# A change to a kernel

A Trainium2 kernel in raw Bass. Each change is traced through the code before it is run; then its result is given, and at the end why.

## The inputs

The reference program's inputs, by name, type and shape:

~~~text
x: float32 [1250, 512]
src: int32 [41250]
dst: int32 [41250]
L0_gnn_W1: float32 [512, 1024]
L0_gnn_att_src1: float32 [8, 128]
L0_gnn_att_dst1: float32 [8, 128]
L0_gnn_b1: float32 [1024]
L0_gnn_W2: float32 [1024, 512]
L0_gnn_att_src2: float32 [8, 64]
L0_gnn_att_dst2: float32 [8, 64]
L0_gnn_b2: float32 [512]
L1_gnn_Wq: float32 [2, 512, 512]
L1_gnn_bq: float32 [2, 512]
L1_gnn_Wk: float32 [2, 512, 512]
L1_gnn_Wv: float32 [2, 512, 512]
L1_gnn_Wo: float32 [2, 512, 512]
L1_gnn_bo: float32 [2, 512]
L1_gnn_W1: float32 [2, 256, 512]
L1_gnn_b1: float32 [2, 256]
L1_gnn_W2: float32 [2, 512, 256]
L1_gnn_b2: float32 [2, 512]
L1_gnn_g1: float32 [2, 512]
L1_gnn_beta1: float32 [2, 512]
L1_gnn_g2: float32 [2, 512]
L1_gnn_beta2: float32 [2, 512]
L1_gnn_ln_g: float32 [512]
L1_gnn_ln_b: float32 [512]
~~~

## The kernel

This version passes the check below. Parts that the changes do not touch are left out, as marked.

~~~python
import itertools
import math
from contextlib import ExitStack, contextmanager
import concourse.bass as bass
from concourse import mybir
ALU = mybir.AluOpType
ACT = mybir.ActivationFunctionType
AX_X = mybir.AxisListType.X
F32 = mybir.dt.float32
F32R = mybir.dt.float32r
F16 = mybir.dt.float16
BF16 = mybir.dt.bfloat16
I32 = mybir.dt.int32
BANK = 512
NEG_SLOPE = 0.2
EPS = 1e-5
TINY = 1e-16
# ... lines 18 to 30 left out
        self.item, self.slot, self.turn, self.total = item, slot, turn, total
# ... lines 32 to 60 left out
class Kernel:
    def __init__(self, nc, x, src):
        self.nc = nc
        self.N, self.D = x.shape
        self.P = divisor(self.N)
        self.T = self.N // self.P
# ... lines 67 to 69 left out
        self.ctx = ExitStack()
    def sb(self, name, shape, dt=F32):
        return self.ctx.enter_context(self.nc.sbuf_tensor(name, shape, dt))
# ... lines 73 to 87 left out
def stage_front(k, ends, x_cols, w, w_turned, atts, x_sb, gat, a_src_rows, log_rows):
    nc, P, T, N, E, H = k.nc, k.P, k.T, k.N, k.E, k.H
# ... lines 90 to 95 left out
    K, M = w.shape[0] // 128, w.shape[1]
    CH = M // H
    DST = 32
# ... lines 99 to 115 left out
    with k.stage("stage_front") as ctx:
        def sb(what, shape, dt=F32):
            return ctx.enter_context(nc.sbuf_tensor(f"{what}_fr", shape, dt))
# ... lines 119 to 139 left out
        att = sb("att", [CH, 2, H])
# ... lines 141 to 150 left out
        turned = [k.sem(f"turned{i}_fr") for i in range(2)]
# ... lines 152 to 195 left out
            def turn(g):
                t, at = g // per_tile, g % per_tile
                dsts = P // per_tile
                sp.wait_ge(group_saved, g + 1)
                sp.dma_start(k.log_counts[at * dsts:(at + 1) * dsts, t].rearrange("d (i j) -> d i j", j=W),
                             counts[:, t % 2, at]).then_inc(turned[t % 2], 16)
# ... lines 202 to 514 left out
    nc, P, T, N = k.nc, k.P, k.T, k.N
# ... lines 516 to 597 left out
    nc, P, T, N = k.nc, k.P, k.T, k.N
# ... lines 599 to 666 left out
class GatBuffers:
    def __init__(self, k, ctx, hidden):
        nc, P, T, N, D, H = k.nc, k.P, k.T, k.N, k.D, k.H
        self.nc, self.hidden = nc, hidden
        self.gap1 = ctx.enter_context(nc.sbuf_tensor("a_dst_gap1", [P, T, H], F32))
        self.spread = [nc.alloc_semaphore(f"a_spread{i}") for i in range(2)]
# ... lines 673 to 675 left out
        places = [nc.sbuf_base + (-nc.sbuf_base) % 32]
        for size in sizes:
            places.append(places[-1] + size)
        ctx.enter_context(nc.sbuf_tensor("gat_room", [128, sum(sizes) // 4], F32))
        self.HIDDEN, self.ROWS, self.PAIR = places[:3]
        self.EARLY = k.EARLY
        self.moments, self.inverse = k.early_moments, k.early_inverse
        self.h1 = self.at("h1", [128, 2, T, BANK], F32, self.HIDDEN)
        self.rows = self.at("rows1", [P, T, hidden], F32, self.ROWS)
        self.pair = self.at("a_pair", [128, 2, 2, N], F32, self.PAIR)
# ... lines 686 to 690 left out
    def at(self, name, shape, dt, place):
        return self.nc.alloc_sbuf_tensor_at(name, shape, dt, offset=place)
def stage_gat(k, gat, w2, bias1, atts, bias2, x, a_src_rows, log_rows, turned_w, next_w, next_source):
    nc, P, T, N, D, H = k.nc, k.P, k.T, k.N, k.D, k.H
# ... lines 695 to 697 left out
    PROBS, KEPT = 4, 3
    HALF = BANK // 2
    K = w2.shape[0] // 128
# ... lines 701 to 703 left out
    A = gat.EARLY
    LATER = PER + H * A
    NEXT_AT, TOP_AT, EXP_AT, ADD_AT, ROOT_AT = PER + 8, LATER + 11, LATER + 13, LATER + 20, LATER + 27
    COLUMNS = 16
# ... lines 708 to 711 left out
    CH = (gat.hidden // H, w2.shape[1] // H)
    with k.stage("stage_gat") as ctx:
        def sb(what, shape, dt=F32):
            return ctx.enter_context(nc.sbuf_tensor(f"{what}_gat", shape, dt))
# ... lines 716 to 719 left out
        probs = gat.at("probs_gat", [P, PROBS, N], F32, work)
        probs_t = gat.at("probs_t_gat", [P, KEPT, T, P], F32, work + 4 * PROBS * N)
# ... lines 722 to 737 left out
        neg_max, sums, sums_safe, inverse = (sb(what, [P, COLUMNS]) for what in ("neg_max", "sums", "sums_safe", "inverse"))
# ... lines 739 to 754 left out
        ramp_done, masked, exp_done, sum_safe, inverted, probs_turned, probs_saved, summed, final_done = (
# ... lines 756 to 778 left out
        def column(u):
            return slice(u % COLUMNS, u % COLUMNS + 1)
# ... lines 781 to 786 left out
        def turned(u):
            at = (u % 2) * 3 * BANK
            return k.psum[0:P, at:at + T // 2 * HALF].rearrange("p (b c) -> p b c", c=HALF)[:, :, 0:2 * P]
        def out_bank(u):
            at = (6 + u % 2) * BANK
            return k.psum[0:P, at:at + CH[u // PER]]
# ... lines 793 to 851 left out
        def _(pe):
            def turn(u):
                pe.wait_ge(exp_done, u + 1)
                if u >= 2:
                    pe.wait_ge(probs_saved, u - 1)
                for i in range(T):
                    block_t = pe.transpose(turned(u)[:, i // 2, (i % 2) * P:(i % 2 + 1) * P],
                                           probs[:, u % PROBS, i * P:(i + 1) * P], k.ident[0:P, 0:P])
                block_t.then_inc(probs_turned, 1)
            def weigh(u):
                _, head, _ = place(u)
                pe.wait_ge(probs_saved, u + 1)
                if u >= 2:
                    pe.wait_ge(final_done, u - 1)
                for i in range(T):
                    rows = gat.h1[0:P, head // 4, i, head % 4 * CH[0]:(head % 4 + 1) * CH[0]]
                    total = pe.matmul(out_bank(u), probs_t_slot(u)[:, i], rows, start=i == 0, stop=i == T - 1)
                total.then_inc(summed, 1)
            def weigh_pair(u):
                pair, head = pairs_before(u), place(u)[1]
# ... lines 872 to 874 left out
                for i in range(T):
                    for odd in range(2):
                        total = pe.matmul(cols_bank(pair)[odd * CH[1]:(odd + 1) * CH[1]],
# ... lines 878 to 880 left out
            def turn_back(u):
                pair = pairs_before(u)
                pe.wait_ge(out_copied, pair + 1)
                pe.transpose(back_bank(pair), out_cols[:, pair % 2], k.ident[0:WIDTH, 0:WIDTH]).then_inc(turned_back, 1)
            def turn_rows(t):
# ... lines 886 to 892 left out
                for c in range(K):
                    block_t = pe.transpose(x_bank(t, c), gat.rows[:, t, c * 128:(c + 1) * 128], k.ident[0:P, 0:P])
                block_t.then_inc(x_turned, 1)
            def project(t):
# ... lines 897 to 901 left out
                for c in range(K):
                    for i, (v, w) in enumerate(((x_high[t % 2], w_high), (x_high[t % 2], w_low), (x_low[t % 2], w_high))):
                        total = pe.matmul(h_bank(t), v[:, c], w[:, c], start=c == 0 and i == 0, stop=c == K - 1 and i == 2)
# ... lines 905 to 947 left out
        def _(act):
# ... lines 949 to 953 left out
            def save_turned(u):
                act.wait_ge(probs_turned, u + 1)
                if u == PER:
                    act.wait_ge(a_stored, 32)
                if PER > u >= KEPT:
                    act.wait_ge(summed, u - KEPT + 1)
                if u >= PER + KEPT2:
                    act.wait_ge(summed, PER + pairs_before(u - KEPT2) + 1)
                act.copy(probs_t_slot(u).rearrange("p (b c) n -> p b (c n)", c=2), turned(u)).then_inc(probs_saved, 1)
# ... lines 963 to 968 left out
            def copy_out(u):
                pair = pairs_before(u)
# ... lines 971 to 1025 left out
            def save_spread(j):
# ... lines 1027 to 1029 left out
                act.activation(gat.pair[0:P, 0, 1, a:b], spread_bank(j), ACT.Copy, scale=NEG_SLOPE).then_inc(spread_saved, 1)
# ... lines 1031 to 1082 left out
        def _(dve):
            def ramp(u):
# ... lines 1085 to 1097 left out
                dve.scalar_tensor_tensor(probs[:, u % PROBS], gat.pair[0:P, head % 2, 0], (gat.gap1, gap2)[layer][:, t, head:head + 1],
                                         gat.pair[0:P, head % 2, 1], ALU.add, ALU.max).then_inc(ramp_done, 1)
            def mask(u):
                t = place(u)[2]
                dve.wait_ge(ramp_done, u + 1)
                dve.tensor_tensor_reduce(probs[:, u % PROBS], probs[:, u % PROBS], k.log_counts[:, t],
                                         -1.0, -FLOOR, ALU.add, ALU.min, neg_max[:, column(u)]).then_inc(masked, 1)
            def safe(u):
                dve.wait_ge(exp_done, u + 1)
                dve.tensor_scalar(sums_safe[:, column(u)], sums[:, column(u)], TINY, None, ALU.add).then_inc(sum_safe, 1)
            def invert(u):
                dve.wait_ge(sum_safe, u + 1)
                dve.reciprocal(inverse[:, column(u)], sums_safe[:, column(u)]).then_inc(inverted, 1)
            def safe_pair(u):
                both = slice(u % COLUMNS, u % COLUMNS + 2)
                dve.wait_ge(exp_done, u + 2)
                dve.tensor_scalar(sums_safe[:, both], sums[:, both], TINY, None, ALU.add).then_inc(sum_safe, 2)
            def invert_pair(u):
                both = slice(u % COLUMNS, u % COLUMNS + 2)
                dve.wait_ge(sum_safe, u + 2)
                dve.reciprocal(inverse[:, both], sums_safe[:, both]).then_inc(inverted, 2)
# ... lines 1119 to 1163 left out
            def add_early(t):
                dve.scalar_tensor_tensor(gat.y[:, t], gat.g[:, t], early_shift[:, t:t + 1], gat.y[:, t], ALU.add, ALU.add
# ... lines 1166 to 1169 left out
            def spread_early():
# ... lines 1171 to 1174 left out
                dve.tensor_scalar(early_spread[:], gat.moments[:, :, 1], EPS, None, ALU.add).then_inc(spread_done, 1)
            def invert_early():
                dve.wait_ge(deviation_done, 1)
                dve.reciprocal(gat.inverse[:], early_deviation[:])
# ... lines 1179 to 1182 left out
            def weigh_atts(t):
                if t == 0:
                    dve.wait_ge(att_loaded, 32)
                    dve.wait_ge(bias_loaded, 32)
                    dve.wait_ge(summed, PER)
                dve.wait_ge(h_saved, t + 1)
                for i, (weighed, done) in enumerate(((src_weighed, src_done), (dst_weighed, dst_done))):
# ... lines 1190 to 1193 left out
                    dve.tensor_reduce(a_all[:, t, i], h_att[:, i].rearrange("p (h c) -> p h c", h=H), AX_X, ALU.add
                                      ).then_inc(done, 1)
                dve.tensor_tensor(h2[:, t], h2[:, t], bias_rows[:], ALU.add)
# ... lines 1197 to 1199 left out
            for t in range(T):
                weigh_atts(t)
                if t + 2 < T:
                    lower_x(t + 2)
            dve.wait_ge(dst_done, T)
# ... lines 1205 to 1210 stand in the diff
        F = hidden // 128
        self.nc = nc
        weight = 4 * C * D
        q_size, x_size = 4 * C * W, 8 * C * W
        self.k_high, self.k_low = base, base + 4 * C * N
        self.w1 = base + 8 * C * N
# ... lines 1217 to 1221 left out
        self.y, self.v_rows = gat.ROWS, gat.ROWS + gat.HALF
        room = gat.ROWS + 2 * gat.HALF
        self.q_chunks = (self.w1, room, room + 8 * C * W, self.w2, self.wk)
        self.wq = room + 16 * C * W
        self.wv = self.wq + 2 * weight
        self.q = self.wv + 2 * weight
# ... lines 1228 to 1235 stand in the diff
        high = self.at(f"{name}_high", [128, ins, outs], F32R, place)
        low = self.at(f"{name}_low", [128, ins, outs], F32R, place + 4 * ins * outs)
        rows = self.at(f"{name}_rows", [128, ins, outs], F32, place + 4 * ins * outs)
        return rows, high, low
def three_passes(pe, out, x_high, x_low, w_high, w_low, first, last):
# ... lines 1241 to 1243 left out
def project_parts(k, ctx, places, x, x_cols, sources, weights, ready, loaded, bq, q_chunks, k_high, k_low, v_rows, logs, log_rows,
              gat, x_rows):
    nc, P, T, N, D, H = k.nc, k.P, k.T, k.N, k.D, k.H
    C, CH = D // 128, D // H
    W, CHUNKS = 2 * P, T // 2
    SCALE = float(CH) ** -0.5
    closing = k.layer == 0
    A = gat.EARLY
    LATE = range(A, T)
    def sb(what, shape, dt=F32):
        return ctx.enter_context(nc.sbuf_tensor(f"{what}_qkv{k.layer}", shape, dt))
    def at(what, shape, dt, place):
        return places.at(f"{what}_qkv{k.layer}", shape, dt, place)
    x_high, x_low = (at(what, [128, 2, C, W], F32R, place) for what, place in (("x_high", places.x_high), ("x_low", places.x_low)))
    q = at("q", [128, C, W], F32, places.q)
# ... lines 1259 to 1267 left out
    if closing:
        e = at("e", [P, 2, D], F32, places.e)
        neg_max, sums, shift, logs_of = (sb(what, [P, T]) for what in ("neg_max", "sums", "shift", "logs_of"))
        stats, moments = sb("stats", [P, T - A, 6]), sb("moments", [P, T - A, 2])
        spread, deviation, inverse = (sb(what, [P, T - A]) for what in ("spread", "deviation", "inverse"))
        max_done, exp_done, logs_done, shift_done, added, stats_done, moments_done, spread_done, deviation_done, \
            inverse_done, normed, turned, cols_saved, rows_stored = (
# ... lines 1275 to 1283 left out
        at = (i * 2 + o // 2) * BANK + o % 2 * W
        return k.psum[:, at:at + W]
    def v_bank(s, t):
        at = (4 + t if s < CHUNKS - 1 else 6 + t) * BANK
# ... lines 1288 to 1319 left out
    def project_tensor(pe):
        def turn(t):
            pe.wait_ge(normed, t + 1)
            if t >= 2:
                pe.wait_ge(cols_saved, t - 1)
            for c in range(C):
                block_t = pe.transpose(turn_bank(t)[:, c * P:(c + 1) * P], gat.y[:, t, c * 128:(c + 1) * 128], k.ident[0:P, 0:P])
            block_t.then_inc(turned, 1)
# ... lines 1328 to 1330 left out
        def by_columns(i, s):
# ... lines 1332 to 1337 left out
            for o in range(C):
                for c in range(C):
                    if s == i == o == 0:
                        pe.wait_ge(low_done, c + 1)
                    total = three_passes(pe, product(i, o), x_high[:, s % 2, c], x_low[:, s % 2, c],
                                         high[:, c, o * 128:(o + 1) * 128], low[:, c, o * 128:(o + 1) * 128],
                                         c == 0, c == C - 1)
            total.then_inc((k_summed, q_summed)[i], 1)
        def by_rows(s, tiles):
# ... lines 1347 to 1350 left out
            for t in tiles:
                for c in range(C):
                    xh, xl = (v[:, s % 2, c, t * P:(t + 1) * P] for v in (x_high, x_low))
                    for i, (v, w) in enumerate(((xh, high), (xh, low), (xl, high))):
                        total = pe.matmul(v_bank(s, t), v, w[:, c, :], start=c == 0 and i == 0, stop=c == C - 1 and i == 2)
            total.then_inc(v_summed, 1)
# ... lines 1357 to 1377 left out
    def project_scalar(act):
        def cut_x(s):
# ... lines 1380 to 1383 left out
            for c in range(C if s == 0 else 0):
                act.copy(x_high[:, 0, c], x[:, c, nodes(0)]).then_inc(high_done, 1)
            if s > 0:
                act.copy(x_high[:, s % 2], x[:, :, nodes(s)]).then_inc(high_done, C)
        def cut_w(j):
            rows, high, _ = weights[j]
            for c in range(C):
                if j >= loaded:
                    act.wait_ge(w_loaded[j][c], 16)
                act.copy(high[:, c], rows[:, c]).then_inc(w_high_done, 1)
        def save_k(s):
            act.wait_ge(k_summed, s + 1)
            act.copy(like_banks(k_high[:, :, nodes(s)]), by_feature(0)).then_inc(k_high_done, 1)
        def save_q(s):
# ... lines 1398 to 1406 left out
            act.copy(q_chunks[s][:, 0], q[:]).then_inc(q_high_done, 1)
        def save_last_v(t):
            act.wait_ge(v_summed, CHUNKS + t)
            act.copy(v_rows[:, T - 2 + t, :], v_bank(CHUNKS - 1, t)).then_inc(v_saved, 1)
# ... lines 1411 to 1415 left out
        def save_cols(t):
            act.wait_ge(turned, t + 1)
            act.copy(x[:, :, t * P:(t + 1) * P], turn_bank(t).rearrange("p (c n) -> p c n", n=P)).then_inc(cols_saved, 1)
        def exponentials():
            for i, t in enumerate(LATE):
                act.wait_ge(max_done, i + 1)
                if i >= 2:
                    act.wait_ge(exp_done, i - 1)
                act.activation(e[:, i % 2], gat.g[:, t], ACT.Exp, bias=neg_max[:, t:t + 1], accum_out=sums[:, t:t + 1]
                               ).then_inc(exp_done, 1)
            act.wait_ge(exp_done, len(LATE))
            act.activation(logs_of[:, A:T], sums[:, A:T], ACT.Ln).then_inc(logs_done, 1)
# ... lines 1428 to 1479 left out
    def project_vector(dve):
# ... lines 1481 to 1489 left out
        def lower_w(j):
            rows, high, low = weights[j]
            for c in range(C):
                dve.wait_ge(w_high_done, (j - ready) * C + c + 1)
                dve.tensor_tensor(low[:, c], rows[:, c], high[:, c].bitcast(F32), ALU.subtract).then_inc(w_low_done, 1)
# ... lines 1495 to 1506 left out
        def add(t):
            dve.scalar_tensor_tensor(gat.y[:, t], gat.g[:, t], shift[:, t:t + 1], gat.y[:, t], ALU.add, ALU.add).then_inc(added, 1)
# ... lines 1509 to 1511 left out
        def measure_late():
# ... lines 1513 to 1525 left out
            dve.tensor_scalar(spread[:], moments[:, :, 1], EPS, None, ALU.add).then_inc(spread_done, 1)
        def invert():
            dve.wait_ge(deviation_done, 1)
            dve.reciprocal(inverse[:], deviation[:]).then_inc(inverse_done, 1)
            dve.wait_ge(inverse_done, 1)
# ... lines 1531 to 1536 left out
        if closing:
# ... lines 1538 to 1553 left out
            invert()
# ... lines 1555 to 1576 left out
    return project_sync, project_tensor, project_scalar, project_vector
def attend_parts(k, ctx, places, q_chunks, k_high, k_low, v_rows, logs, log_rows, weights, sources, att, x_rows, ln_b, x_biased):
    nc, P, T, N, D, H = k.nc, k.P, k.T, k.N, k.D, k.H
    CH = D // H
    W = 2 * P
    UNITS, CHUNKS = T * H, T // 2
# ... lines 1583 to 1601 stand in the diff
    bias_loaded = k.sem(f"bias_loaded_att{k.layer}")
    logs_loaded = [k.sem(f"logs_loaded{i}_att{k.layer}") for i in range(KEPT)]
    rows_loaded, last_rows_loaded, w_high_done, w_low_done = (
        k.sem(f"{what}_att{k.layer}") for what in ("rows_loaded", "last_rows_loaded", "w_high_done", "w_low_done"))
    cuts = []
    for rows, high, low in weights:
        step = BANK // rows.shape[2]
        cuts += [(rows, high, low, a, a + step) for a in range(0, rows.shape[1], step)]
# ... lines 1610 to 1618 stand in the diff
        lo, hi = odd * N, (odd + 1) * N
# ... lines 1620 to 1640 stand in the diff
            for a, b in row_parts(P):
                sp.dma_start(logs[a:b, t % KEPT], log_rows[t * P + a:t * P + b, :]).then_inc(logs_loaded[t % KEPT], 16)
        def load_x(i):
            for half in range(2):
                cols = slice(half * D // 2, (half + 1) * D // 2)
                sp.wait_ge(x_stored, 32 * (2 * i + half))
# ... lines 1647 to 1651 left out
        for r in range(T // 2):
            if biased and r == 0:
                sp.dma_start(bias_rows[:], ln_b.rearrange("(o d) -> o d", o=1).to_broadcast([P, D])).then_inc(bias_loaded, 16)
            if r == 1:
                sp.wait_ge(k.v_summed, CHUNKS + 1)
                sp.wait_ge(scored, PER_CHUNK)
                for (rows, _, _), source in zip(weights[:-1], sources[:-1]):
                    sp.dma_start(rows[:], source).then_inc(rows_loaded, 16)
            if r == CHUNKS - 1:
                sp.wait_ge(scored, r * PER_CHUNK)
# ... lines 1662 to 1669 left out
    def attend_gpsimd(pool):
        if biased:
            pool.wait_ge(bias_loaded, 16)
        for i in range(2 * T if biased else 0):
            cols = slice(i % 2 * D // 2, (i % 2 + 1) * D // 2)
            pool.wait_ge(x_loaded, 32 * (i + 1))
            pool.tensor_tensor(x_tile[:], x_tile[:], bias_rows[:, cols], ALU.add).then_inc(x_added, 1)
    def attend_tensor(pe, by_rows):
        def score(p):
            t, c = p // PER_TILE, p % PER_TILE
            halves = q_chunks[t // 2][:, :, c, t % 2 * P:(t % 2 + 1) * P]
            if p >= 1:
                pe.wait_ge(masked, 2 * p)
            even, odd = columns(0), columns(1)
            streams = []
            for o, found in ((0, even), (1, odd)):
# ... lines 1686 to 1690 left out
            for _, o, a, b, i in sorted(streams):
                half, keys = ((0, k_high), (0, k_low), (1, k_high))[i]
                if o == 1 and i == 0 and (a, b) == odd[-1]:
                    pe.wait_ge(shared_done, p + 1)
                total = pe.matmul(k.psum[0:P, a:b], halves[own(o), half], keys[own(o), c, a - o * N:b - o * N],
                                  start=i == 0, stop=i == 2)
# ... lines 1697 to 1757 stand in the diff
                act.wait_ge(rows_loaded, 16 * (len(weights) - 1))
# ... lines 1759 to 1778 stand in the diff
        def mask(u):
            t = tile_of(u)
            if u == 0:
                dve.wait_ge(k.first_logs_loaded, 32 * KEPT)
            if t >= KEPT and u % H == 0:
# ... lines 1784 to 1813 stand in the diff
        project_sync, project_tensor, project_scalar, project_vector = project_parts(k, ctx, places, *projected)
        attend_sync, attend_tensor, attend_scalar, attend_vector, attend_gpsimd = attend_parts(k, ctx, places, *attended)
        block = ctx.enter_context(k.nc.Block(f"project_attend{k.layer}"))
        @block.sync
        def _(sp):
# ... lines 1819 to 1833 left out
def stage_tail(k, places, att, x_cols, weights, bo, b1, b2, norms, y, out, next_weights, next_sources, x_biased,
               ln_g):
    nc, P, T, N, D = k.nc, k.P, k.T, k.N, k.D
    C, F = D // 128, b1.shape[0] // 128
    W, CHUNKS = 2 * P, T // 2
    with k.stage("stage_tail") as ctx:
        def sb(what, shape, dt=F32):
            return ctx.enter_context(nc.sbuf_tensor(f"{what}_tl{k.layer}", shape, dt))
        def at(what, shape, dt, place):
            return places.at(f"{what}_tl{k.layer}", shape, dt, place)
        wo, w1, w2 = ((high, low) for _, high, low in weights)
        in_high, in_low = (at(f"in_{half}", [128, 2, C, W], F32R, places.in_high + 8 * C * W * i) for i, half in enumerate(("high", "low")))
        f_place = places.in_high + 16 * C * W
        f = at("f", [128, F, W], F32, f_place + 16 * F * W)
        f_high, f_low = (at(f"f_{half}", [128, 2, F, W], F32R, f_place + 8 * F * W * i) for i, half in enumerate(("high", "low")))
# ... lines 1849 to 1854 left out
        spread, deviation, inverse, moved = (sb(what, [128, 2, C]) for what in ("spread", "deviation", "inverse", "moved"))
# ... lines 1856 to 1884 left out
        def _(sp):
# ... lines 1886 to 1894 left out
            for j, ((rows, _, _), source) in enumerate(zip(next_weights, next_sources)):
                sp.dma_start(rows[:], source.rearrange("(c p) o -> p c o", p=128)).then_inc(next_loaded[j], 16)
# ... lines 1897 to 1905 left out
        def _(pe):
            def project(s):
                if s > 0:
                    pe.wait_ge(low_done, (s + 1) * C)
                for o in range(C):
                    if s >= 1:
                        pe.wait_ge(added, (s - 1) * C + o + 1)
                    for c in range(C):
                        if s == 0 and o == 0:
                            pe.wait_ge(low_done, c + 1)
                        total = three_passes(pe, result(o), in_high[:, s % 2, c], in_low[:, s % 2, c],
                                             wo[0][:, c, o * 128:(o + 1) * 128], wo[1][:, c, o * 128:(o + 1) * 128],
                                             c == 0, c == C - 1)
                    total.then_inc(summed, 1)
            def widen(s):
# ... lines 1921 to 1923 left out
                for o in range(F):
                    for c in range(C):
                        total = three_passes(pe, hidden(s, o), in_high[:, s % 2, c], in_low[:, s % 2, c],
                                             w1[0][:, c, o * 128:(o + 1) * 128], w1[1][:, c, o * 128:(o + 1) * 128],
                                             c == 0, c == C - 1)
                total.then_inc(f_summed, 1)
            def widen_first():
                for c in range(C):
                    pe.wait_ge(low_done, CHUNKS * C + c + 1)
                    for o in range(F):
                        total = three_passes(pe, hidden(CHUNKS, o), in_high[:, CHUNKS % 2, c], in_low[:, CHUNKS % 2, c],
                                             w1[0][:, c, o * 128:(o + 1) * 128], w1[1][:, c, o * 128:(o + 1) * 128],
                                             c == 0, c == C - 1)
                total.then_inc(f_summed, 1)
            def narrow(s):
                pe.wait_ge(f_low_done, s - CHUNKS + 1)
                for o in range(C):
                    pe.wait_ge(added, (s - 1) * C + o + 1)
                    for c in range(F):
                        total = three_passes(pe, result(o), f_high[:, s % 2, c], f_low[:, s % 2, c],
                                             w2[0][:, c, o * 128:(o + 1) * 128], w2[1][:, c, o * 128:(o + 1) * 128],
                                             c == 0, c == F - 1)
                    total.then_inc(summed, 1)
# ... lines 1947 to 1954 left out
        def _(act):
            def cut(s):
                if 2 <= s < CHUNKS:
                    act.wait_ge(summed, (s - 1) * C)
                if s == CHUNKS + 1:
                    act.wait_ge(summed, CHUNKS * C)
# ... lines 1961 to 1965 left out
                for c in range(C if s == 0 else 0):
                    act.copy(in_high[:, 0, c], source[:, c, nodes(0)]).then_inc(high_done, 1)
                if s > 0:
                    act.copy(in_high[:, s % 2], source[:, :, nodes(s)]).then_inc(high_done, C)
            def cut_normed(c):
# ... lines 1971 to 1974 left out
                act.copy(in_high[:, CHUNKS % 2, c], y[:, c, nodes(0)]).then_inc(high_done, 1)
            def begin_second():
                deviate_half(0)
                act.wait_ge(summed, (CHUNKS - 1) * C)
# ... lines 1979 to 2004 left out
            def cut_next(c):
                rows, high, _ = next_weights[0]
# ... lines 2007 to 2037 left out
        def _(dve):
# ... lines 2039 to 2048 left out
            def add(s, c, bias):
# ... lines 2050 to 2126 left out
            def lower_next(c):
                rows, high, low = next_weights[0]
# ... lines 2129 to 2153 left out
def stage_final(k, cols, y, out):
    nc, P, T, N, D = k.nc, k.P, k.T, k.N, k.D
# ... lines 2156 to 2159 left out
    with k.stage("stage_final") as ctx:
        def sb(what, shape, dt=F32):
            return ctx.enter_context(nc.sbuf_tensor(f"{what}_fin", shape, dt))
        z, x1, g = sb("z", [P, T, D]), k.x1, k.ln_gain[0:P]
        stats, moments = sb("stats", [P, 2, T, 6]), sb("moments", [P, 2, T, 2])
        spread, deviation, inverse = (sb(what, [P, 2, T]) for what in ("spread", "deviation", "inverse"))
        scaled, scaled_first, turned, gained, added, stats_done, moments_done, out_stored = (
# ... lines 2167 to 2179 left out
        def pair(v, r, i):
# ... lines 2181 to 2191 left out
        def _(pe):
            def turn(t):
                pe.wait_ge(scaled, t // 2 * C + C // 2)
                if t == 0:
                    pe.wait_ge(scaled_first, C // 2)
                if t >= RING:
                    pe.wait_ge(gained, t - RING + 1)
                for c in range(C):
                    block_t = pe.transpose(z_bank(t)[:, c * 128:(c + 1) * 128], cols[:, c, t * P:(t + 1) * P], k.ident[:])
                block_t.then_inc(turned, 1)
# ... lines 2202 to 2204 left out
        def _(act):
# ... lines 2206 to 2209 left out
            def deviate(r, i):
                act.wait_ge(spread_done[r], i + 1)
                act.activation(pair(deviation, r, i), pair(spread, r, i), ACT.Sqrt).then_inc(deviation_done[r], 1)
# ... lines 2213 to 2230 left out
        def _(dve):
# ... lines 2232 to 2239 left out
            def invert(r, i):
                dve.wait_ge(deviation_done[r], i + 1)
                dve.reciprocal(pair(inverse, r, i), pair(deviation, r, i)).then_inc(inverse_done[r], 1)
            def measure_first(i):
                for t in tiles(i):
                    dve.wait_ge(turned, t + 1)
# ... lines 2246 to 2266 left out
            def centres(i):
                invert(1, i)
                dve.wait_ge(inverse_done[1], i + 1)
                dve.scalar_tensor_tensor(centre[:, 2 * i:2 * i + 2], moments[:, 1, 2 * i:2 * i + 2, 0], -1.0,
                                         pair(inverse, 1, i), ALU.mult, ALU.mult).then_inc(centred, 1)
            done = {"stats": 0, "moments": 0}
            for c in range(C // 2):
                dve.tensor_scalar(cols[:, c, nodes(0)], y[:, c, nodes(0)], k.norm_scale[:, 1, c:c + 1],
                                  k.norm_shift[:, 1, c:c + 1], ALU.mult, ALU.add).then_inc(scaled_first, 1)
# ... lines 2276 to 2283 left out
def build(nc, **a):
    src, dst, x = a["src"], a["dst"], a["x"]
    k = Kernel(nc, x, src)
    P, T, N, D, H = k.P, k.T, k.N, k.D, k.H
    with k.ctx:
        k.psum = k.ctx.enter_context(nc.psum_tensor("banks", [128, 8 * BANK], F32))
# ... lines 2290 to 2341 left out
        F = w["b1"].shape[1] // 128
        layers = w["Wq"].shape[0]
        k.norm_scale, k.norm_shift = k.sb("norm_scale", [128, 2, D // 128]), k.sb("norm_shift", [128, 2, D // 128])
        with ExitStack() as ctx:
            places = LayerBuffers(k, ctx, gat, nc.sbuf_base + (-nc.sbuf_base) % 32, F * 128)
            inputs = [[next_w if (layer, name) == (0, "wk") else places.halves(f"{name}{layer}", C, D, place)
                       for name, place in (("wk", places.wk), ("wq", places.wq), ("wv", places.wv))] for layer in range(layers)]
            for layer in range(layers):
                k.layer = layer
                sources = [[w[name][i] for name in ("Wk", "Wq", "Wv")] for i in range(layer, min(layer + 2, layers))]
                k_high, k_low = (places.at(f"k_{half}{layer}", [128, C, N], F32R, place)
                                 for half, place in (("high", places.k_high), ("low", places.k_low)))
                v_rows = places.at(f"v_rows{layer}", [P, T, D], F32, places.v_rows)
                y = places.at(f"logs_or_y{layer}", [128, C, N], F32, places.y)
                logs = y[0:P]
                q_chunks = [places.at(f"q_chunk{i}_{layer}", [128, 2, C, 2 * P], F32R, place) for i, place in enumerate(places.q_chunks)]
                weights = [places.halves(f"{name}{layer}", ins, outs, place) for name, ins, outs, place in (
                    ("wo", C, D, places.wo), ("w1", C, F * 128, places.w1), ("w2", F, D, places.w2))]
                stage_project_attend(
                    k, places,
                    (feature_cols, x_cols, sources[0], inputs[layer], 1, 3 if layer else 1, w["bq"][layer], q_chunks,
                     k_high, k_low, v_rows, logs, log_rows, gat, x_rows),
                    (q_chunks, k_high, k_low, v_rows, logs, log_rows, weights,
                     [w[name][layer].rearrange("(c p) o -> p c o", p=128) for name in ("Wo", "W1", "W2")],
                     feature_cols, x_rows, a["L1_gnn_ln_b"], x_biased))
                stage_tail(k, places, feature_cols, x_cols, weights, w["bo"][layer], w["b1"][layer], w["b2"][layer],
# ... lines 2368 to 2370 left out
INPUTS = ("x", "src", "dst") + tuple(f"L0_gnn_{name}" for name in (
    "W1", "att_src1", "att_dst1", "b1", "W2", "att_src2", "att_dst2", "b2")) + tuple(f"L1_gnn_{name}" for name in (
        "Wq", "bq", "Wk", "Wv", "Wo", "bo", "W1", "b1", "W2", "b2", "g1", "beta1", "g2", "beta2", "ln_g", "ln_b"))
TURNED = tuple(f"L1_gnn_{name}" for name in ("Wq", "Wk", "Wv", "Wo", "W1", "W2"))
def kernel(**inputs):
# ... lines 2376 to 2382 stand in the diff
        if name in TURNED:
            array = array.transpose(0, 2, 1)
        array = np.ascontiguousarray(array)
        arrays[f"in_{name}_dram"] = array
        args[name] = nc.dram_tensor(f"in_{name}_dram", array.shape, mybir.dt.from_np(array.dtype), kind="ExternalInput").ap()
    places = divisor(inputs["x"].shape[0])
    for name, array in (("ends_by_place", np.stack([np.asarray(inputs[v]).reshape(-1, places).T for v in ("src", "dst")], 1)),
# ... lines 2390 to 2400 left out
~~~

## The check

Each version is built for the chip and then run in the instruction-level simulator with its race detector on. The run must end, and the outputs must be finite and agree with the reference within bounds. A version can fail by a data race, a semaphore race, a deadlock, NaN or inf, wrong values, a read of memory that it has not written, or a refusal by the build. The simulator fills memory that was never written with NaN and refuses most reads of bytes that still belong to an earlier tile. The race detector takes semaphore waits and drains, with what follows from them, as order. Queue order serves between TensorE's matmuls and transposes, except in the row-tile case below; on another engine it does not order a compute instruction's write after an earlier compute instruction's read, whatever the distance. It also counts as data races, when nothing orders them, two engines on one PSUM bank and 32-partition quadrant, reads included; two matmuls from different row tiles of one tiling mode into one bank and quadrant; and two Pool instructions in which different Q7 cores both read or both write the same 16 partitions, the cores being counted from each operand's start partition. A wait on an engine's compute instruction covers its earlier compute instructions. Most reads of SBUF or PSUM bytes last written under another tensor's name are refused, padding included.

## Change 1, to the kernel above

~~~diff
--- before.py
+++ after.py
@@ -1205,6 +1205,7 @@
             dve.tensor_scalar(gap2[:], a_all[:, :, 1], 1.0 - NEG_SLOPE, None, ALU.mult).then_inc(gap_done, 1)
             attend(1)
 class LayerBuffers:
+    SLOTS, TURNED = 6, 4
     def __init__(self, k, ctx, gat, base, hidden):
         nc, P, T, N, D, H = k.nc, k.P, k.T, k.N, k.D, k.H
         C, W, CH = D // 128, 2 * P, D // H
@@ -1228,8 +1229,10 @@
         self.e = self.q + q_size
         self.bias_rows = self.w1 + 8 * C * F * 128
         self.probs = self.wq
+        self.probs_t = self.probs + (4 * self.SLOTS * N + 31) // 32 * 32
         self.in_high = base
-        ctx.enter_context(nc.sbuf_tensor("layer_room", [128, (self.e + 8 * D - base) // 4], F32))
+        end = max(self.e + 8 * D, self.probs_t + 4 * self.TURNED * N)
+        ctx.enter_context(nc.sbuf_tensor("layer_room", [128, (end - base) // 4], F32))
     def at(self, name, shape, dt, place):
         return self.nc.alloc_sbuf_tensor_at(name, shape, dt, offset=place)
     def halves(self, name, ins, outs, place):
@@ -1583,19 +1586,18 @@
     PAIRS = UNITS // 2
     PER_TILE, PER_CHUNK = H // 2, H
     KEPT = 4
-    SLOTS = 4
-    TURNED = 4
+    SLOTS, TURNED = places.SLOTS, places.TURNED
     COLUMNS = 16
-    CUTS = ((0, 4), (4, 7), (7, 10))
-    PIECES = len(CUTS)
-    TENANTS = 2 * PIECES + 1
+    STEP = 4
+    PIECES = 2 * T // STEP
+    SAVED = PIECES - 1
     biased = k.layer == 0
     def sb(what, shape, dt=F32):
         return ctx.enter_context(nc.sbuf_tensor(f"{what}_att{k.layer}", shape, dt))
     def at(what, shape, dt, place):
         return places.at(f"{what}_att{k.layer}", shape, dt, place)
     probs = at("probs", [P, SLOTS, N], F32, places.probs)
-    probs_t = at("probs_t", [P, TURNED, T, P], F32, places.probs + 4 * SLOTS * N)
+    probs_t = at("probs_t", [P, TURNED, T, P], F32, places.probs_t)
     neg_max, sums, sums_safe, inverse = (sb(what, [P, COLUMNS]) for what in ("neg_max", "sums", "sums_safe", "inverse"))
     x_tile, bias_rows = sb("x_tile", [P, D // 2]), at("bias_rows", [P, D], F32, places.bias_rows)
     x_loaded, x_added, x_stored = (k.sem(f"{what}_att{k.layer}") for what in ("x_loaded", "x_added", "x_stored"))
@@ -1610,9 +1612,9 @@
     late = weights[-1][0].shape[1] * weights[-1][0].shape[2] // BANK
     cut_at = {2 * PER_CHUNK + 2 * i: i for i in range(len(cuts) - late)}
     cut_at.update({(CHUNKS - 1) * PER_CHUNK + 3 + i: len(cuts) - late + i for i in range(late)})
-    shared_done, scored, masked, exp_done, sum_safe, inverted, divided, piece_turned, piece_saved, summed, att_saved = (
+    shared_done, scored, masked, exp_done, sum_safe, inverted, divided, piece_turned, piece_saved, last_saved, summed, att_saved = (
         k.sem(f"{what}_att{k.layer}") for what in ("shared_done", "scored", "masked", "exp_done", "sum_safe", "inverted", "divided",
-                                          "piece_turned", "piece_saved", "summed", "att_saved"))
+                                          "piece_turned", "piece_saved", "last_saved", "summed", "att_saved"))
     def scores(odd):
         return k.psum[0:P, odd * N:(odd + 1) * N]
     def columns(odd):
@@ -1620,21 +1622,22 @@
         edges = [lo] + [b for b in range(0, 8 * BANK, BANK) if lo < b < hi] + [hi]
         found = list(zip(edges, edges[1:]))
         return found[-1:] + found[:-1] if odd == 0 else found[1:] + found[:1]
-    def ring(pair, tenant):
-        return (5 + (pair * TENANTS + tenant) % 3) * BANK
-    def turned(u, j):
-        lo, hi = CUTS[j]
-        at = ring(u // 2, u % 2 * PIECES + j)
-        return k.psum[0:P, at:at + (hi - lo) * P]
-    def out_bank(p):
-        at = ring(p + 1, 2 * PIECES)
-        return k.psum[:, at:at + P]
+    def turned(j):
+        at = (5 + j % 3) * BANK
+        return k.psum[0:P, at:at + STEP * P]
+    def turned_to(p, j):
+        rows = probs_t[:].rearrange("p (pair odd) c n -> p pair (odd c n)", odd=2)[:, p % (TURNED // 2)]
+        return rows[:, j * STEP * P:(j + 1) * STEP * P]
+    def out_bank():
+        return k.psum[:, 7 * BANK:7 * BANK + P]
     def tile_of(u):
         return u // H
     def own(odd):
         return slice(odd * CH, (odd + 1) * CH)
     def column(u):
         return slice(u % COLUMNS, u % COLUMNS + 1)
+    def columns_of(p):
+        return slice(2 * p % COLUMNS, 2 * p % COLUMNS + 2)
     def attend_sync(sp):
         def load_logs(t):
             sp.wait_ge(masked, (t - KEPT + 1) * H)
@@ -1697,61 +1700,67 @@
                 if o == 0 and i == 2 and (a, b) == even[0]:
                     total.then_inc(shared_done, 1)
             total.then_inc(scored, 1)
-        def turn(u):
-            q, odd = u // 2, u % 2
-            pe.wait_ge(divided, u + 1)
-            for j, (lo, hi) in enumerate(CUTS):
-                if odd:
-                    pe.wait_ge(piece_saved, 2 * q * PIECES + j + 1)
-                elif j < PIECES - 1 and q >= 1:
-                    pe.wait_ge(piece_saved, (2 * q - 1) * PIECES + j + 2)
-                elif q >= 2:
-                    pe.wait_ge(att_saved, q - 1)
-                for i in range(lo, hi):
-                    block_t = pe.transpose(turned(u, j)[:, (i - lo) * P:(i - lo + 1) * P],
+        def turn(p):
+            pe.wait_ge(divided, 2 * p + 1)
+            for j in range(PIECES):
+                if j == 0 and p >= 1:
+                    pe.wait_ge(piece_saved, SAVED * p)
+                if j == 1 and p >= 1:
+                    pe.wait_ge(last_saved, p)
+                if j == 2 and p >= 2:
+                    pe.wait_ge(att_saved, p - 1)
+                if j >= 3:
+                    pe.wait_ge(piece_saved, SAVED * p + j - 2)
+                for n in range(j * STEP, (j + 1) * STEP):
+                    u, i = 2 * p + n // T, n % T
+                    if n == T:
+                        pe.wait_ge(divided, 2 * p + 2)
+                    block_t = pe.transpose(turned(j)[:, (n - j * STEP) * P:(n - j * STEP + 1) * P],
                                            probs[:, u % SLOTS, i * P:(i + 1) * P], k.ident[0:P, 0:P])
                 block_t.then_inc(piece_turned, 1)
         def weigh(p):
-            pe.wait_ge(piece_saved, (2 * p + 2) * PIECES + (PIECES + 1 if p + 1 < PAIRS else 0))
+            pe.wait_ge(piece_saved, SAVED * (p + 1) + (3 if p + 1 < PAIRS else 0))
+            pe.wait_ge(last_saved, p + 1)
+            if p + 1 == PAIRS:
+                pe.wait_ge(att_saved, p)
             for i in range(T):
                 for u in (2 * p, 2 * p + 1):
                     odd, h = u % 2, u % H
-                    total = pe.matmul(out_bank(p)[own(odd)], v_rows[:, i, h * CH:(h + 1) * CH],
+                    total = pe.matmul(out_bank()[own(odd)], v_rows[:, i, h * CH:(h + 1) * CH],
                                       probs_t[:, u % TURNED, i], start=i == 0, stop=i == T - 1)
             total.then_inc(summed, 1)
         by_rows(CHUNKS - 1, (0,))
         pe.wait_ge(k.k_low_done, CHUNKS)
         pe.wait_ge(k.q_saved, CHUNKS)
         pe.wait_ge(k.q_low_done, CHUNKS)
-        for p in range(PAIRS + 2):
+        for p in range(PAIRS + 3):
             if p < PAIRS:
                 score(p)
             if p == 0:
                 by_rows(CHUNKS - 1, (1,))
-            if p == 1:
+            if p == 2:
                 pe.wait_ge(k.v_saved, CHUNKS + 1)
-            if 1 <= p <= PAIRS:
-                turn(2 * p - 2)
-                turn(2 * p - 1)
-            if p >= 2:
-                weigh(p - 2)
+            if 2 <= p < PAIRS + 2:
+                turn(p - 2)
+            if p >= 3:
+                weigh(p - 3)
     def attend_scalar(act, save_last_v):
         def exponential(u):
             act.wait_ge(masked, u + 1)
             act.activation(probs[:, u % SLOTS], probs[:, u % SLOTS], ACT.Exp, scale=-1.0,
                            bias=neg_max[:, column(u)], accum_out=sums[:, column(u)]).then_inc(exp_done, 1)
-        def save_turned(u):
-            if u >= TURNED:
-                act.wait_ge(summed, (u - TURNED) // 2 + 1)
-            for j, (lo, hi) in enumerate(CUTS):
-                act.wait_ge(piece_turned, u * PIECES + j + 1)
-                act.copy(probs_t[:, u % TURNED, lo:hi].rearrange("p c n -> p (c n)"), turned(u, j)).then_inc(piece_saved, 1)
+        def save_turned(p):
+            if p >= TURNED // 2:
+                act.wait_ge(summed, p - TURNED // 2 + 1)
+            for j in range(SAVED):
+                act.wait_ge(piece_turned, p * PIECES + j + 1)
+                act.copy(turned_to(p, j), turned(j)).then_inc(piece_saved, 1)
         def save_att(p):
             t = tile_of(2 * p)
             if p == 0:
                 act.wait_ge(k.cols_stored, 16)
             act.wait_ge(summed, p + 1)
-            act.copy(att[:, p % PER_TILE, t * P:(t + 1) * P], out_bank(p)).then_inc(att_saved, 1)
+            act.copy(att[:, p % PER_TILE, t * P:(t + 1) * P], out_bank()).then_inc(att_saved, 1)
         def cut_w(i):
             rows, high, _, a, b = cuts[i]
             if i == 0:
@@ -1759,20 +1768,19 @@
             if i == len(cuts) - late:
                 act.wait_ge(last_rows_loaded, 16)
             act.copy(high[:, a:b], rows[:, a:b]).then_inc(w_high_done, 1)
-        for p in range(PAIRS + 2):
-            if 1 <= p <= PAIRS:
-                save_turned(2 * p - 2)
-                save_turned(2 * p - 1)
+        for p in range(PAIRS + 3):
             if p == 0:
                 save_last_v(0)
+            if 2 <= p < PAIRS + 2:
+                save_turned(p - 2)
             if p < PAIRS:
                 exponential(2 * p)
             if p == 0:
                 save_last_v(1)
-            if p >= 2:
-                save_att(p - 2)
             if p < PAIRS:
                 exponential(2 * p + 1)
+            if p >= 3:
+                save_att(p - 3)
             if p in cut_at:
                 cut_w(cut_at[p])
     def attend_vector(dve):
@@ -1784,30 +1792,41 @@
                 dve.wait_ge(logs_loaded[t % KEPT], 32 * (t // KEPT))
             dve.wait_ge(scored, u // 2 + 1)
             if u >= SLOTS:
-                dve.wait_ge(piece_turned, (u - SLOTS + 1) * PIECES)
+                dve.wait_ge(piece_turned, (u - SLOTS) // 2 * PIECES + PIECES)
             dve.tensor_tensor_reduce(probs[:, u % SLOTS], scores(u % 2), logs[:, t % KEPT],
                                      -1.0, -FLOOR, ALU.add, ALU.min, neg_max[:, column(u)]).then_inc(masked, 1)
-        def safe(u):
-            dve.wait_ge(exp_done, u + 1)
-            dve.tensor_scalar(sums_safe[:, column(u)], sums[:, column(u)], TINY, None, ALU.add).then_inc(sum_safe, 1)
+        def save_last(p):
+            if p >= TURNED // 2:
+                dve.wait_ge(summed, p - TURNED // 2 + 1)
+            dve.wait_ge(piece_turned, (p + 1) * PIECES)
+            dve.tensor_copy(turned_to(p, SAVED), turned(SAVED)).then_inc(last_saved, 1)
+        def safe(p):
+            dve.wait_ge(exp_done, 2 * p + 2)
+            dve.tensor_scalar(sums_safe[:, columns_of(p)], sums[:, columns_of(p)], TINY, None, ALU.add).then_inc(sum_safe, 1)
+        def invert(p):
+            dve.wait_ge(sum_safe, p + 1)
+            dve.reciprocal(inverse[:, columns_of(p)], sums_safe[:, columns_of(p)]).then_inc(inverted, 1)
         def divide(u):
-            dve.wait_ge(sum_safe, u + 1)
-            dve.reciprocal(inverse[:, column(u)], sums_safe[:, column(u)]).then_inc(inverted, 1)
-            dve.wait_ge(inverted, u + 1)
+            dve.wait_ge(inverted, u // 2 + 1)
             dve.tensor_scalar(probs[:, u % SLOTS], probs[:, u % SLOTS], inverse[:, column(u)], None, ALU.mult
                               ).then_inc(divided, 1)
         def lower_w(i):
             rows, high, low, a, b = cuts[i]
             dve.wait_ge(w_high_done, i + 1)
             dve.tensor_tensor(low[:, a:b], rows[:, a:b], high[:, a:b].bitcast(F32), ALU.subtract).then_inc(w_low_done, 1)
-        for p in range(PAIRS):
-            mask(2 * p)
-            mask(2 * p + 1)
+        for p in range(PAIRS + 2):
+            if p < PAIRS:
+                mask(2 * p)
+                mask(2 * p + 1)
+            if p >= 2:
+                save_last(p - 2)
             if p - 1 in cut_at:
                 lower_w(cut_at[p - 1])
-            for u in (2 * p, 2 * p + 1):
-                safe(u)
-                divide(u)
+            if 1 <= p <= PAIRS:
+                safe(p - 1)
+                invert(p - 1)
+                divide(2 * p - 2)
+                divide(2 * p - 1)
     return attend_sync, attend_tensor, attend_scalar, attend_vector, attend_gpsimd
 def stage_project_attend(k, places, projected, attended):
     with k.stage(f"stage_project_attend{k.layer}") as ctx:
@@ -2376,7 +2395,7 @@
     import numpy as np
     import concourse.bacc as bacc
     from concourse.bass_utils import run_bass_kernel_spmd
-    nc = bacc.Bacc("TRN2", target_bir_lowering=False, num_devices=1)
+    nc = bacc.Bacc("TRN2", target_bir_lowering=False, num_devices=1, dynamic_dma_scratch_size=4096)
     arrays, args = {}, {}
     for name in INPUTS:
         array = np.asarray(inputs[name])
~~~

### Trace

**Step 1. The hunks.**
- `LayerBuffers`: `SLOTS, TURNED = 6, 4`, a 32-byte aligned `probs_t`, and `layer_room` sized by a max.
- `attend_parts` constants: `CUTS` and `TENANTS` go; `STEP = 4`, `PIECES = 2*T//STEP`, `SAVED = PIECES - 1`; new semaphore `last_saved`.
- `ring` becomes fixed banks `5 + j % 3`, with `out_bank` in bank 7; `turned_to` and `columns_of` are added.
- PE: `turn` and `weigh` work per pair, one trip later (`PAIRS + 3` trips).
- - ACT: `save_turned(p)` saves four pieces, and `save_att` comes after both exponentials.
- DVE: `save_last`, pairwise `safe` and `invert`, divides one trip later.
- `dynamic_dma_scratch_size=4096`.

**Step 2. Sizes.** The old `CUTS` end at 10, so T = 10, CHUNKS = 5, PIECES = 5, SAVED = 4. Old DVE trips end at PAIRS-1, so each `cut_at` key had to be at most PAIRS-2 for its `lower_w` to run. `(CHUNKS-1)*PER_CHUNK+3+i` then fits H = 8, D = 512, PAIRS = 40, with `late` at most 4 (keys 35 to 38). The new DVE loop runs to p = 41, so every `p - 1 in cut_at` is still reached. The value of P is not printed; four blocks of at most 128 columns fit one 512-column bank.

**Step 3. Does `turned_to` match the reader?** `probs_t` is [P,4,T,P]; the view joins slots 2(p%2) and 2(p%2)+1 into 20P columns. Transpose n goes to column nP: unit 2p + n//10, block n%10. `weigh` reads `probs_t[:, u % TURNED, i]`, the same place. Piece j covers n = 4j to 4j+3, and n = 10 lies in piece 2, where `divided` 2p+2 is awaited before the first odd block. The mapping is right.

**Step 4. Are the banks handed over safely?** Pieces 0 to 4 use banks 5, 6, 7, 5, 6.
- Bank 5: piece 0 of pair p follows piece 3 of p-1, covered by `piece_saved` 4p. Piece 3 follows piece 0, covered by 4p+1.
- Bank 6: piece 1 follows piece 4 of p-1, which DVE reads; `last_saved` p covers it. Piece 4 follows piece 1: 4p+2. ACT's read thus ends before PE writes and DVE reads.
- Bank 7: the PE order is turn(p), weigh(p-1), turn(p+1). Piece 2 of pair p follows weigh(p-2): `att_saved` p-1 for p at least 2. For p = 1 it follows turn(0)'s piece 2, covered by `piece_saved` 4. weigh(p) follows piece 2 of p+1: 4(p+1)+3. The last, weigh(39), follows weigh(38) with no turn between, and `pe.wait_ge(att_saved, p)` demands 39, which counts `save_att(38)`.
- The first use of banks 6 and 7 follows the last chunk's V tiles; `k.v_saved` of CHUNKS+1 now stands at p = 2, just before turn(0).

No two engines meet on a bank there. The two weigh groups remain in separate 64-partition halves.

**Step 5. Are the `probs` slots reused too early?** mask(6) waits for `piece_turned` 0//2*5+5 = 5, all of pair 0; mask(7) also waits for 5. mask(20) waits for 40, pairs 0 to 7, and 20-6 = 14 is pair 7. mask(79) waits for 185: pair 36, unit 73. PE reads are finished before each overwrite.

**Step 6. The `probs_t` slots.** ACT and DVE both wait for `summed` p-1 from p = 2, which is weigh(p-2), the previous holder. weigh(p) waits for both writers, `piece_saved` at least 4(p+1) and `last_saved` p+1. At its last trip the extra three is dropped, correctly.

**Step 7. The column buffers.** `columns_of(p)` is two even-aligned columns of 16. safe(p) waits for `exp_done` 2p+2; `sum_safe` and `inverted` rise once per pair and are awaited as p+1 and u//2+1. Could safe(8) overwrite columns still read by DVE's own invert(0)? Queue order does not serve there. Its wait for `exp_done` 18 follows from mask(17), which awaited turn(5), which awaited `divided` of pair 5, later than invert(0). The same chain covers `inverse`, `sums` and `neg_max`.

**Step 8. Is there a cycle of waits?** Trip p of PE: score(p) needs `masked` 2p, from DVE trip p-1. turn(p-2) needs divides of pair p-2, also DVE trip p-1, whose exponentials are ACT trip p-2. Before those divides DVE runs save_last(p-3), which needs turn(p-3) in PE trip p-1; its pieces 3 and 4 need ACT's save_turned(p-3), early in ACT trip p-1. ACT reaches that after save_att(p-5), from weigh(p-5) in PE trip p-2. Each edge points to an earlier trip or stays within one, and none points to a later trip.

DVE trip p also runs `lower_w(cut_at[p-1])`, needing the end of ACT trip p-1: save_att(p-4) from weigh(p-4). That needs `piece_saved` 4(p-3)+3 and `last_saved` p-3, the latter from DVE trip p-2. No cycle. First trips: mask(0) to mask(5) wait on scores alone. Ends: DVE trip 41 saves pair 39, PE trip 42 weighs it, and ACT trip 42 stores it. Totals meet: `piece_saved` 160, `last_saved` 40, `att_saved` 40.

**Step 9. Overlap with projection data.** `probs` starts at `wq`; `wv` begins 16384 bytes on, and by_rows(CHUNKS-1, (1,)) still reads it at p = 0. With N at most 1280 (scores stay below bank 5), slots 0 and 1 end by 10240. Slot 3 or later can touch `wv`, but mask(3) awaits `scored` 2, issued by PE after by_rows. The constraint list says a wait on an engine's compute instruction covers its earlier compute instructions. `probs_t` may cover `wv`, `q` and `e`: its first write follows turn(0), after by_rows, after `k.q_low_done`, and after the V values whose input came out of `e`'s chain. Every byte of the `probs_t` pair is written by its own name before weigh. `layer_room` was enlarged to contain it.

**Step 10. Space.** For N = 1250, W = 250, measured from `wq`: old end 32768+4000+4096 = 40864; new end 30016+20000 = 50016, growth 9152. For N = 1280 growth is 10240. The scratch, by the Trainium skill 16 KiB per partition, falls to 4 KiB and gives back 12288, so the layer stage ends lower than before. Whether left-out code issues Pool-queue DMAs needing a larger ring cannot be seen; printed Pool work is arithmetic only.

**Step 11. Legality.** `dve.tensor_copy` takes fp32 from PSUM to SBUF. The Trainium skill lets VectorE read PSUM and puts a matmul output within one bank; both hold.

**Step 12. Weighing.** No fault was found. The riskiest access is bank 7, shared by piece 2 and the weighed sums, closed in the middle trips by `att_saved` p-1 and `piece_saved` SAVED*(p+1)+3, and at the last `weigh` by `att_saved` p. The remaining doubt is the smaller scratch and unseen placements. The forecast is that the version should pass.

Verdict before the run: it passes the check (chance of passing: 80 in 100).

### Result

The version passed the check. It also gave the right result on a Trainium2 chip.

## Why change 1 passed

A near version failed with a data race:

~~~text
PsumBankConflict: PSUM bank conflict (core 0): Activation READ(banks) and the earlier PE WRITE(banks) both use PSUM bank 7, partitions 0-31, and nothing orders them: the earlier instruction is PE instruction #7439 and engine Activation is only synchronized with PE instructions through #7438.
Prior Instruction I-14098 :  PE Matmult wait:S[last_saved_att0]>=40 out=[dt.float32@banks_set+3584:[[4096, 64], [1, 125]]] in=[dt.float32@probs_t_att0_10472_set+2500:[[5000, 125], [1, 125]], dt.float32@v_rows0_10451_set+384:[[5120, 125], [1, 64]]] start_tensor_calc=True stop_tensor_calc=False tile_size=(128, 64) tile_position=(0, 0) 
[cut]
~~~

From that version to this one:

~~~diff
--- before.py
+++ after.py
@@ -1722,4 +1722,6 @@
             pe.wait_ge(piece_saved, SAVED * (p + 1) + (3 if p + 1 < PAIRS else 0))
             pe.wait_ge(last_saved, p + 1)
+            if p + 1 == PAIRS:
+                pe.wait_ge(att_saved, p)
             for i in range(T):
                 for u in (2 * p, 2 * p + 1):
~~~

The tightest place is PSUM bank 7. `turned(2)` and the fixed `out_bank()` share it, so ACT must finish `save_att` there before PE writes again.

In a middle trip PE runs `turn(p+1)` before `weigh(p)`. Piece 2 of `turn(p+1)` waits for `att_saved` p, and `weigh(p)` then waits for `piece_saved` 4(p+1)+3, which is the save of that piece. The end differs. After `weigh(38)` no turn follows, the `+ 3` falls to 0, and `piece_saved` 160 with `last_saved` 40 say nothing of `save_att(38)`, which ACT issues after `save_turned(39)`. There `if p + 1 == PAIRS: pe.wait_ge(att_saved, p)` asks for 39 and closes the gap.

The near version lacked just those two lines. Its message shows PE #7439 waiting for `last_saved_att0` >= 40 and writing at offset 3584 = 7 × 512, from `probs_t` slot 2 and head 6 (384 / 64): unit 78, the first matmul of `weigh(39)`. The ACT read is ordered only after #7438, so it is likely `save_att(38)`; the message does not name it. The deciding rule is the Trainium skill's PSUM page: two engines on one bank and quadrant must be ordered, a read included.

The trace in hindsight. The forecast was right. Step 4 decided it: it found that `weigh(39)` follows `weigh(38)` "with no turn between" and that the wait "demands 39, which counts `save_att(38)`", exactly the pair the near version left unordered.

One remark in step 8 is false: it says `mask(0)` to `mask(5)` "wait on scores alone", but the printed `mask` also has `dve.wait_ge(k.first_logs_loaded, 32 * KEPT)` at `u == 0`. The slip did not change the forecast, and the run ended without a deadlock. The recounts agree, among them `piece_saved` 160, `probs_t` at 30016, growth 9152, and 185 for mask(79). The message also bears out the inferred shapes: P = 125, ten row blocks of 512, heads of 64.

Step 9's remark on `e`'s chain rested partly on left-out lines, and step 10 left the smaller DMA scratch open. The passing build and run settle both for this version, and the chip run gave the right result.

To carry over. When pipelined stages share a PSUM bank and a steady-state wait passes through a neighbour's step, trace the last trip, where that step is missing, and look for a direct wait on the reader's semaphore.
